# A change to a kernel

A Trainium2 kernel in raw Bass. Each change is traced through the code before it is run; then its result is given, and at the end why.

## The inputs

The reference program's inputs, by name, type and shape:

~~~text
x: float32 [16, 256, 512]
ctx_2048: float32 [16, 256, 512]
L0_attn_qkv_w: float32 [3072, 512]
L0_attn_qkv_b: float32 [3072]
L0_attn_out_w: float32 [512, 2048]
L0_attn_out_b: float32 [512]
L0_attn_sinks: float32 [32]
L0_xattn_ssm_kernel: float32 [32, 512]
L0_xattn_D: float32 [32]
L0_ffn_factors: float32 [8, 512, 512]
L0_ffn_bias: float32 [512]
~~~

## The kernel

This version passes the check below. Parts that the changes do not touch are left out, as marked.

~~~python
import math
from collections import namedtuple
from contextlib import ExitStack
import numpy as np
import concourse.bass as bass
from concourse import mybir
F32 = mybir.dt.float32
I32 = mybir.dt.int32
F32R = mybir.dt.float32r
ALU = mybir.AluOpType
ACT = mybir.ActivationFunctionType
AX = mybir.AxisListType
P = 128
B, T, D = 16, 256, 512
NT = T // P
KD = D // P
HD = 64
NKV, QM = 8, 4
NH = NKV * QM
GS = NKV // 2
NU = QM + 2
NO = GS * QM // 2
# ... lines 23 to 26 left out
CH, CD = 32, 8
RANK = 8
NPAIR = CD * (CD + 1) // 2
BG = 8
ALONE = 6
NBG = B // BG
NY = BG * NPAIR
# ... lines 34 to 36 left out
def rope_tables():
# ... lines 38 to 41 left out
    low = half * math.log(icl / (beta * 2 * math.pi)) / math.log(theta)
    high = half * math.log(icl / (alpha * 2 * math.pi)) / math.log(theta)
    ramp = np.clip((np.arange(half, dtype=np.float32) - low) / (high - low), 0.0, 1.0)
# ... lines 45 to 61 left out
class Space:
    def __init__(self, nc, ctx):
# ... lines 64 to 71 left out
        words = self.pairs + 8 * NY
        ctx.enter_context(nc.sbuf_tensor("arena", [P, words], F32))
        self.base = nc.sbuf_base - 4 * words
        self.id_sb = ctx.enter_context(nc.sbuf_tensor("id_sb", [P, P], F32))
        self.queries = self.at("queries", self.big, B, KD, T)
        self.factors = self.at("factors", self.fsum, KD, D)
        self.banks = ctx.enter_context(nc.psum_tensor("banks", [P, 2 * KD, 512], F32))
    def at(self, name, first, *dims, dt=F32):
        return self.nc.alloc_sbuf_tensor_at(name, [P, *dims], dt, offset=self.base + 4 * first)
def attention_part(nc, ctx, space, conv, mix, x, wqkv, bqk, bv, wout, bout, sinks, rope, masks, ident, factors, ssm_pad,
                   dcoef, x1_dram, q2_dram, pad_dram, x1_stored, x1t_stored, qk_done, v_done, m_ready, sin_ready, v_ready,
# ... lines 83 to 85 left out
    def sb(name, shape, dt=F32):
        return ctx.enter_context(nc.sbuf_tensor(name, shape, dt))
    def sem(name):
        return ctx.enter_context(nc.semaphore(name))
# ... lines 90 to 103 left out
    fsum, id_sb = space.factors, space.id_sb
    bqk_sb = sb("bqk_sb", [P, 2, QM + 1, 2])
# ... lines 106 to 135 left out
    through = sb("through", [P, 1])
    sP = space.banks[:, 0:GS]
    wP, pP, vP, oP = [space.banks[:, GS + i] for i in range(4)]
# ... lines 139 to 164 left out
    xt_hi = sem("xt_hi")
    xt_lo = sem("xt_lo")
# ... lines 167 to 189 left out
    def wait(eng, s, value):
        if isinstance(value, int) and value <= 0:
            return
        eng.wait_ge(s, value)
    class Body:
        def __init__(self, m, sweep, number=None):
            self.m, self.sweep, self.number = m, sweep, number
            self.first = number == 0
            self.drain = number == NM
            self.joint = number == HM
        def here(self, p, lag):
            n = p - lag
            return not (self.first and n < 0) and not (self.drain and n >= 0)
# ... lines 203 to 208 left out
        return y.sweep == 0 and not (y.number == HM - 1 and p >= 4)
    def x_after(y, p):
        return y.sweep == 0 and y.number != HM - 1
    def x_next(y, p, j):
        return p % 4 in (1, 2) and j == 0 and fresh(y, p)
    def late(y, lag, p):
        if y.number is None:
            return y.sweep == 1
        return 2 * y.number + p // 4 - lag >= B
    X1_AT = {2: 0, 4: 1}
    X1_LAST = {2: 0, 3: 1}
    def x1_here(y, p, j):
        tiles = X1_LAST if y.drain and p >= 4 else X1_AT
        return tiles.get(2 * (p % 4) + j) if late(y, 3, p) else None
    UNIT_AT = {0: 0, 1: 1, 3: 2, 5: 3, 6: 4, 7: 5}
    V_UNIT = 4
    def unit_of(p, j):
        return UNIT_AT.get(2 * (p % 4) + j)
# ... lines 227 to 232 stand in the diff
    RESIDUAL_AT = {3: 0, 7: 1}
    PARTS_AT = {1: [1], 2: [2, 3], 3: [4], 4: [5, 6], 5: [7], 7: [0]}
    def residual_tile(y, p, j):
        return None if y.first else RESIDUAL_AT.get(2 * (p % 4) + j)
    def parts_of(y, p, j):
        sl = 2 * (p % 4) + j
        if y.first and p < 7 or y.drain and p == 7 and j == 1:
            return []
        return PARTS_AT.get(sl, [])
    def split_now(y, p, j):
        k = 2 * p + j
        if y.first and k < NS - 3:
            return [(3 + k, 3 + k)]
        if y.number == HM - 1 and k in (9, 10, 12, 14, 15):
            n = (9, 10, 12, 14, 15).index(k)
            return [(NS + n, n)]
        if y.joint and k in (0, 13, 14, 15):
            n = NU - 1 if k == 0 else NU + k - 13
# ... lines 251 to 254 left out
    def split_last(y, p, j):
        k = 2 * p + j - 1
        if y.first or y.number == 1 and k < 0:
# ... lines 258 to 274 left out
    def sync(sp):
# ... lines 276 to 301 left out
        def x_save(v, s):
            sp.wait_ge(xt_lo, 2 * v + 2)
            for part, t in enumerate((xTh, xTl)):
                sp.dma_start(xt_dram[v, part], t[:, s].rearrange("p c q -> p (c q)").bitcast(F32)).then_inc(xt_saved[s], 16)
        def x_reload(y, v, s):
            wait(sp, qk_done, (QM + 1) * (v - 1))
# ... lines 308 to 332 left out
        def body(y):
            m = y.m
            if y.first:
# ... lines 336 to 341 left out
            if y.drain:
                conv.first_loads(sp)
# ... lines 344 to 374 left out
        conv.more_loads(sp)
        sp.wait_ge(x1t_evac, 2 * B)
        sp.dma_start(q2_dram[B - 1], x1T).then_inc(x1t_stored, 16)
    def tensor(pe):
        pe.wait_ge(id_in, 16)
        def x_transposes(v, t, bank=wP):
            pe.wait_ge(xn_ready, 2 * v + t + 1)
            if v == 1:
                pe.wait_ge(m_ready, 1)
            elif v > 1:
                pe.wait_ge(m_ready, (QM + 1) * (v - 1) + 2 + t)
            if v > 0:
                wait(pe, xt_lo, 2 * v + t)
            for c in range(KD):
                last = pe.transpose(bank[:, c * P:(c + 1) * P], xn[:, t, c * P:(c + 1) * P], id_sb[:])
            last.then_inc(xt_done, 1)
        def x1_transposes(r, t, roped, bank=wP):
            n = 2 * (r - B) + t
            pe.wait_ge(x1n_ready, n + 1)
            if roped is not None:
                pe.wait_ge(m_ready, roped)
                wait(pe, x1t_evac, n)
            for c in range(KD):
                last = pe.transpose(bank[:, c * P:(c + 1) * P], x1n[:, t, c * P:(c + 1) * P], id_sb[:])
            last.then_inc(x1t_done, 1)
        def unit_free(y, p, n):
            v = y.window(p)
            if v == 0:
                wait(pe, m_ready, (0, 0, 0, 2, 1, 4)[n])
# ... lines 404 to 411 stand in the diff
                wait(pe, m_ready, (QM + 1) * v)
            else:
                pe.wait_ge(m_ready, (QM + 1) * v + n)
            if n in (2, 3):
                if fresh(y, p):
                    pe.wait_ge(xt_lo, 2 * v + n + 1)
                elif late(y, 3, p):
                    pe.wait_ge(x1t_evac, 2 * (v - 3 - B) + n - 1)
        def unit(y, p, n):
            v = y.window(p)
            s = p // 4
            if n == 0:
                if y.sweep:
                    pe.wait_ge(xt_loaded[s], 32 * (y.m - HM + 1))
                else:
                    pe.wait_ge(xt_lo, 2 * v + 2)
            if (y.first or y.joint) and p < 4:
                pe.wait_ge(lo_done, NS * y.sweep + n + 1)
# ... lines 430 to 432 left out
            if n == V_UNIT:
# ... lines 434 to 446 left out
        def scores(y, p):
            v = y.window(p - 2)
            g = 8 * y.m + p - 2
            pe.wait_ge(qr_ready, (QM + 1) * v + (p - 2) % 4 + 2)
# ... lines 451 to 459 left out
        def p_transposes(y, p, j):
# ... lines 461 to 463 left out
            for a in range(2):
                for t in range(NT):
                    last = pe.transpose(pP[:, (2 * a + t) * P:(2 * a + t + 1) * P],
                                        pr[:, (2 * p + 2 + j) % 4, a, t * P:(t + 1) * P], id_sb[:])
            last.then_inc(pt_done, 1)
        def pv(y, u, j):
            h = 16 * y.m + 2 * u + j
            s = j % 2
            pe.wait_ge(pt_masked, h + 1)
            if h == 0:
                pe.wait_ge(m_ready, 3)
            pe.wait_ge(v_ready, y.window(u) + 1)
            wait(pe, ot_lo, h)
            for k in range(NT):
                for a in range(2):
                    g = 2 * j + a
                    last = pe.matmul(vP[a * HD:(a + 1) * HD, k * P:T], vv[:, (u // 4) % 2, k, g * HD:(g + 1) * HD],
                                     pT[:, s, a, 2 * k * P:2 * P + k * P], start=(k == 0), stop=(k == 1))
            last.then_inc(pv_done, 1)
        def out_projection(y, p, s):
            back = 1 if s == 0 else 2
            v = y.window(p) - back
            o = (p // 4 - back) % 2
            t, k = divmod(s, 4)
            if t == 0:
                pe.wait_ge(ot_lo, 8 * v + 2 * k + 2)
            if y.first:
                pe.wait_ge(m_ready, QM + 1)
            if y.number in (0, 1):
                pe.wait_ge(lo_done, NU + k + 1)
            if y.number in (HM, HM + 1):
                if 2 * y.number + p // 4 - back == B and t == 0:
                    pe.wait_ge(lo_done, NS + NU + k + 1)
            if k == 0:
                wait(pe, x1_ready, 2 * v + t)
            steps = [(oTh, woh), (oTl, woh), (oTh, wol)]
            for c in (2 * k, 2 * k + 1):
                for n, (a, w) in enumerate(steps):
                    last = pe.matmul(oP[:], a[:, o, c, t * P:(t + 1) * P], w[:, c, :],
                                     start=(c == 0 and n == 0), stop=(c == NO - 1 and n == 2))
            last.then_inc(out_done, 1)
        def idle_transposes(count):
            for n in range(count):
                pe.transpose(pP[:, 0:P], id_sb[:], id_sb[:])
        idle_transposes(16)
        x_transposes(0, 0)
        x_transposes(0, 1, oP)
        idle_transposes(6)
        def body(y):
            for p in range(8):
                for j in range(2):
                    if y.here(p, 3):
# ... lines 516 to 521 left out
                    if j == 0 and y.here(p, 2):
                        scores(y, p)
                    u, jj = (p - 4, 1) if j == 0 else (p - 3, 0)
                    if y.here(u, 0):
                        pv(y, u, jj)
                    if x1_here(y, p, j) is not None:
                        x1_transposes(y.window(p) - 3, x1_here(y, p, j),
                                      (QM + 1) * 2 * B if y.drain else (QM + 1) * y.window(p) + 1 + p % 4)
                    if y.drain and p == 3 and j == 1:
                        conv.first_products(pe)
# ... lines 532 to 534 left out
        conv.second_products(pe)
# ... lines 536 to 538 left out
    def scalar(act):
        def split_high(i, n):
            src, landed, count = raw_of(i)
            act.wait_ge(landed, count)
            if i >= NS and n < NU:
                if n == V_UNIT:
                    act.wait_ge(v_done, B)
                else:
                    act.wait_ge(qk_done, (QM + 1) * (B - 1) + rope_index(n) + 1)
# ... lines 548 to 550 left out
        def x_high(v, s, t, saves, bank=wP):
            act.wait_ge(xt_done, 2 * v + t + 1)
            wait(act, qk_done, (QM + 1) * (v - 1))
# ... lines 554 to 556 left out
        def bent(y, p, i, bank):
            v = y.window(p)
            s = (p // 4 + i) % 2
            act.wait_ge(qk_done, (QM + 1) * v + i + 1)
            wait(act, qr_ready, (QM + 1) * v + i - 1)
# ... lines 562 to 565 left out
        def exps(y, p, j):
            h = 16 * y.m + 2 * (p - 2) + j
            s = (2 * p + j) % 4
            act.wait_ge(masked, h + 1)
            wait(act, den_ready, h - 3)
            for a in range(2):
                for t in range(NT):
                    cols = slice(t * P, (t + 1) * P)
                    i = 2 * a + t
                    act.activation(pr[:, s, a, cols], pr[:, s, a, cols], ACT.Exp, bias=mx[:, s, i:i + 1],
                                   scale=-1.0, accum_out=ac[:, s, i:i + 1])
            act.wait_ge(sk_ready, h + 1)
            act.activation(es[:, s, :], sk[:, s, :], ACT.Exp).then_inc(es_ready, 1)
# ... lines 579 to 585 left out
            c = 2 * (u % 4) + j
            act.wait_ge(pv_done, h + 1)
            wait(act, out_done, 8 * (y.window(u) - 2) + 4 + c // 2 + 1)
            act.copy(oTh[:, (u // 4) % 2, c], vP[:, 0:T]).then_inc(ot_hi, 1)
        def x1_evac(r, t, bank=wP):
            n = 2 * (r - B) + t
            act.wait_ge(x1t_done, n + 1)
            wait(act, x1t_stored, 16 * (r - B))
            act.copy(x1T[:, :, t * P:(t + 1) * P], bank[:].rearrange("p (c n) -> p c n", c=KD)).then_inc(x1t_evac, 1)
        act.dma_start(id_sb[:], ident).then_inc(id_in, 16)
        split_high(0, 0)
        x_high(0, 0, 0, 0)
        x_high(0, 0, 1, 0, oP)
        split_high(1, 1)
        split_high(2, 2)
        act.wait_ge(rope_in, 48)
        def body(y):
            for p in range(8):
# ... lines 604 to 609 stand in the diff
                    if x_next(y, p, j):
                        x_high(y.window(p) + 1, (p // 4 + 1) % 2, p % 4 - 1, y.m + p // 4)
                    u, jj = (p - 4, 1) if j == 0 else (p - 3, 0)
                    if y.here(u, 0):
                        o_high(y, u, jj)
                    if x1_here(y, p, j) is not None:
                        x1_evac(y.window(p) - 3, x1_here(y, p, j))
# ... lines 617 to 623 stand in the diff
                            split_high(i, n)
                if y.number == 1 and p == 0:
                    act.wait_ge(tap_added, 1)
                    act.copy(tap_h[:], taps[:]).then_inc(tap_hi, 1)
                if y.drain and p in (4, 6):
                    conv.first_queries(act, p // 2 - 2)
                if y.drain and p == 4:
                    mix.factors_high(act)
        bodies(body)
        for t in range(NT):
            x1_evac(2 * B - 1, t, sP[:, 2 + t])
    def gpsimd(pool):
        pool.memset(mhalf[:], -0.5).then_inc(mhalf_set, 1)
        pool.wait_ge(mhalf_set, 1)
        def power(src, dst, ready, done, n):
            pool.wait_ge(ready, n)
            pool.tensor_tensor(dst[:], src[:], mhalf[:], ALU.pow).then_inc(done, 1)
        def rotate(y, p, i):
# ... lines 642 to 644 left out
            pool.wait_ge(bent_ready, (QM + 1) * v + i + 1)
            if y.first and p == 0 and i == 0:
                pool.wait_ge(rope_in, 48)
            pool.tensor_tensor(m2[:, s], m2[:, s], rope_sb[:, 1 if i == 0 else 0, 1:3], ALU.mult).then_inc(sin_ready, 1)
            pool.wait_ge(sin_ready, (QM + 1) * v + i + 1)
            pool.wait_ge(m_ready, (QM + 1) * v + i + 1)
# ... lines 651 to 655 left out
                dst = qT[:, (i - 1) % 2]
            pool.tensor_tensor(dst, m1[:, s], m2[:, s], ALU.add).then_inc(qr_ready, 1)
        def sinks_shifted(y, p, j):
            h = 16 * y.m + 2 * (p - 2) + j
            s = (2 * p + j) % 4
            sweep = 0 if y.joint and p < 2 else y.sweep
            head = NH // 2 * sweep + GS * ((p - 2) % 4) + 2 * j
            pool.wait_ge(masked, h + 1)
            pool.tensor_tensor(sk[:, s, :].rearrange("p (a t) -> p a t", a=2), mx[:, s, :].rearrange("p (a t) -> p a t", a=2),
                               sink_sb[:, head:head + 2].unsqueeze(2).broadcast_to([P, 2, NT]), ALU.add).then_inc(sk_ready, 1)
        power(veps, rstd, ve_ready, rstd_ready, 1)
        power(veps, rstd, ve_ready, rstd_ready, 2)
        def split_low(i, n):
            src, _, _ = raw_of(i)
            pool.wait_ge(lo_done, i)
            pool.wait_ge(hi_done, i + 1)
            pool.tensor_tensor(placed(n, wl, wol), src, placed(n, wh, woh).bitcast(F32), ALU.subtract).then_inc(lo_done, 1)
        def body(y):
# ... lines 674 to 679 stand in the diff
                        pool.wait_ge(xb_landed, 16 * (y.window(p) - 1))
# ... lines 681 to 687 stand in the diff
                    for i, n in split_now(y, p, j):
                        if y.first and n >= NU:
                            split_low(i, n)
                    if p % 4 == 3 and j == 0 and x_after(y, p):
                        power(veps, rstd, ve_ready, rstd_ready, y.window(p) + 3)
                    if p % 4 == 0 and j == 0 and late(y, 3, p):
                        power(ve2, rs2, ve2_ready, rs2_ready, y.window(p) - 3 - B + 1)
                if y.number == 1:
                    if p > 0:
                        pool.wait_ge(f_in, 16 * p)
                        pool.dma_start(fsum[:], factors[p], accum_op=ALU.add, max_dma_last_dim=4 * D).then_inc(f_in, 16)
                    else:
                        pool.dma_start(fsum[:], factors[0]).then_inc(f_in, 16)
                if y.drain and p in (2, 3):
                    conv.first_pairs(pool, p - 2)
                if y.first and p == 7:
                    pool.wait_ge(tap_in, 32)
                    pool.tensor_tensor(taps[:, P - 1:P], taps[:, P - 1:P], through[:], ALU.add).then_inc(tap_added, 1)
# ... lines 706 to 710 left out
    def vector(dve):
# ... lines 712 to 720 left out
        def layernorm_end(dst, src, mvv, rs, done, t):
            dve.tensor_scalar(dst[:, t, :], src[:, t, :], mvv[:, t, 0:1], rs[:, t:t + 1],
                              ALU.subtract, ALU.mult).then_inc(done, 1)
# ... lines 724 to 733 left out
        def x_low(v, s, t, bank=wP):
            dve.wait_ge(xt_hi, 2 * v + t + 1)
            dve.tensor_tensor(xTl[:, s, :, t * P:(t + 1) * P], bank[:].rearrange("p (c n) -> p c n", c=KD),
                              xTh[:, s, :, t * P:(t + 1) * P].bitcast(F32), ALU.subtract).then_inc(xt_lo, 1)
# ... lines 738 to 741 left out
        def turned(y, p, i, bank):
# ... lines 743 to 746 left out
            wait_apart(dve, passed, (bent_ready, (QM + 1) * v + i + 1), (qr_ready, (QM + 1) * v + i - 1))
            for half in range(2):
                last = dve.scalar_tensor_tensor(m1[:, s, half], bank[:, half * T:(half + 1) * T], bias[:, half:half + 1],
                                                tab[:, 0], ALU.add, ALU.mult)
            last.then_inc(m_ready, 1)
        def v_evac(y, p):
# ... lines 753 to 755 left out
            dve.tensor_tensor(vv[:, p // 4], wP[:].rearrange("p (t n) -> p t n", t=NT),
                              bv_sb[:, y.sweep].unsqueeze(1).broadcast_to([P, NT, GS * HD]), ALU.add).then_inc(v_ready, 1)
        def mask_min(y, p, j):
            h = 16 * y.m + 2 * (p - 2) + j
            s = (2 * p + j) % 4
            pair = slice(2 * j, 2 * j + 2)
            wait_apart(dve, passed, (mask_landed, 16), (s_done, 8 * y.m + p - 1), (pt_done, h - 3), (es_ready, h - 3))
            dve.copy_predicated(sP[:, pair, 2 * P:3 * P], mask_sb[:, 0:P].bitcast(I32).unsqueeze(1).broadcast_to([P, 2, P]),
                                sP[:, pair, P:2 * P]).then_inc(merged, 1)
            for t in range(NT):
                if t:
                    wait_apart(dve, passed, (merged, h + 1))
                for a in range(2):
                    last = dve.tensor_tensor_reduce(pr[:, s, a, t * P:(t + 1) * P], sP[:, 2 * j + a, 2 * t * P:(2 * t + 1) * P],
                                                    mask_sb[:, t * P:(t + 1) * P], 1.0, 3.0e38, ALU.add, ALU.min,
                                                    mx[:, s, 2 * a + t:2 * a + t + 1])
            last.then_inc(masked, 1)
        def divide(y, u, j):
# ... lines 774 to 781 left out
            dve.tensor_tensor(quarters, quarters, rden[:, s].unsqueeze(2).broadcast_to([P, 2 * NT, P]), ALU.mult).then_inc(pn_ready, 1)
        def mask_transposed(y, p, j):
# ... lines 784 to 787 left out
            dve.tensor_tensor(pT[:, j, :, P:SK].rearrange("p a (u q) -> p a u q", u=2),
                              src.unsqueeze(2).broadcast_to([P, 2, 2, P]),
                              mask_sb[:, 2 * P:4 * P].rearrange("p (u q) -> p u q", u=2).unsqueeze(1).broadcast_to([P, 2, 2, P]),
                              ALU.mult).then_inc(pt_masked, 1)
# ... lines 792 to 797 left out
        def residual(y, p, t):
# ... lines 799 to 806 left out
            dve.tensor_tensor(x1[:, t, :], oP[:], xb[:, t, :], ALU.add).then_inc(x1_ready, 1)
# ... lines 808 to 820 left out
            ln1_end(0, t)
        split_low(0, 0)
        x_low(0, 0, 0)
        x_low(0, 0, 1, oP)
        split_low(1, 1)
        for t in range(NT):
            ln1_stats(1, t)
        split_low(2, 2)
        for t in range(NT):
            ln1_end(1, t)
        dve.wait_ge(rope_in, 48)
        def body(y):
            for p in range(8):
                for j in range(2):
                    for i, n in split_last(y, p, j):
                        split_low(i, n)
                    if y.drain and p == 5 and j == 1:
                        conv.first_sums(dve)
# ... lines 839 to 844 stand in the diff
                        mask_transposed(y, p, j)
                    n = unit_of(p, j)
                    early = 2 * (p % 4) + j in (1, 3) and not fresh(y, p) and not y.drain
                    if early:
                        mask_min(y, p, j)
                    if n is not None and not y.drain:
                        if y.first and n == V_UNIT and p < 4:
                            dve.wait_ge(c_in, 16 * NCONST)
                        if n == V_UNIT:
                            v_evac(y, p)
                        else:
# ... lines 856 to 862 stand in the diff
                        o_low(y, u, jj)
                    sl = 2 * (p % 4) + j
                    if sl in (4, 6) and x_after(y, p):
                        ln1_stats(y.window(p) + 2, (sl - 4) // 2)
                    if sl in (0, 1) and fresh(y, p) and not (y.first and p == 0):
                        ln1_end(y.window(p) + 1, sl)
                    if sl == 4 and late(y, 2, p):
                        ln2_stats(y.window(p) - 2, 0)
                    if sl == 0 and late(y, 3, p):
                        ln2_stats(y.window(p) - 3, 1)
                    if sl in (1, 2) and late(y, 3, p):
                        ln2_end(y.window(p) - 3, sl - 1)
                    if y.first:
                        for i, n in split_now(y, p, j):
                            if n < NU:
                                split_low(i, n)
                if y.drain and p >= 4:
                    mix.factors_low(dve, p - 4)
# ... lines 881 to 885 left out
def conv_part(nc, ctx, space, ctx_in, pad_dram, q2_dram, x1t_stored, qk_done, v_done, m_ready, sin_ready, v_ready, qr_ready,
              masked, pt_masked, ot_lo, out_done, x1_ready, x1t_evac, tap_out, one_added, res_ready, res_placed):
    def sem(name):
        return ctx.enter_context(nc.semaphore(name))
    kk = space.at("kk", space.tables, 2, KD, 12, BG)
    tap = space.at("tap", space.tables + 2 * KD * 12 * BG, 2, D)
    kv = space.at("kv", space.moving, 2, KD, NY)
    qs = space.at("qs", space.moving + 2304, 2, KD, 12, BG)
    res = space.at("res", space.moving + 3072, 2, KD, CD * BG)
    terms = space.at("terms", space.moving + 5632, 2, KD, 5 * 8 * BG)
    tap_hi = space.at("conv_tap_hi", space.probs, 2, D, dt=F32R)
    tap_lo = space.at("conv_tap_lo", space.probs + 2 * D, 2, D, dt=F32R)
    kv_hi = space.at("kv_hi", space.pairs, 2, 2, NY, dt=F32R)
    kv_lo = space.at("kv_lo", space.pairs + 4 * NY, 2, 2, NY, dt=F32R)
# ... lines 900 to 913 left out
    terms_ready = sem("terms_ready")
    three_added = sem("three_added")
    two_added = sem("two_added")
    NCU = NBG * CH
    NQK, NV = 2 * B * (QM + 1), 2 * B
# ... lines 919 to 923 left out
    finished = [max(u for u in range(NCU) if order[u][0] == bg) + 1 for bg in range(NBG)]
    def where(u):
        return order[u][0], order[u][1], u % 2
    def split(u):
        return ALONE <= u < NCU - ALONE
# ... lines 929 to 931 left out
    def diagonals(i, h, columns):
        return bass.AP(tensor=pad_dram.tensor, offset=(i * CH + h) * PADW, ap=[[1, P], [1, columns]])
    def wait(eng, s, value):
        if value > 0:
            eng.wait_ge(s, value)
# ... lines 937 to 959 left out
    def load_queries(sp, b):
        sp.wait_ge(x1t_stored, 16 * (b + 1))
        sp.dma_start(big[:, b], q2_dram[b]).then_inc(q_landed[b // BG], 16)
    def first_loads(sp):
        sp.wait_ge(tap_out, 48)
        sp.wait_ge(m_ready, NQK)
        sp.wait_ge(sin_ready, NQK)
        sp.wait_ge(v_ready, NV)
# ... lines 968 to 970 left out
        for b in range(BG + BG // 2):
# ... lines 972 to 975 left out
    def sync(sp):
        load_taps(sp, 3)
        for u in range(4, NCU):
# ... lines 979 to 983 left out
    def contexts(u):
        k0 = kk[:, u % 2, :, 0:8, :].rearrange("p c i b -> p c (i b)")
        row = k0.ap[1][0]
        def later(first, apart, count, half):
            c = 2 * half if half is not None else 0
            n = KD if half is None else 2
            return bass.AP(tensor=k0.tensor, offset=k0.offset + c * row + first * BG,
                           ap=[list(k0.ap[0]), [row, n], [BG, count], [1, 8 * BG]])
        return k0, later
    def pairs(pool, u):
# ... lines 994 to 996 left out
        n = 8 * BG
        k0, later = contexts(u)
        pool.tensor_tensor(kv[:, s, :, 0:4 * n].rearrange("p c (d n) -> p c d n", d=4),
                           k0.unsqueeze(2).broadcast_to([P, KD, 4, n]), later(0, 1, 4, None), ALU.mult)
        pool.tensor_tensor(kv[:, s, :, 4 * n:NY],
                           kk[:, s, :, 0:4, :].rearrange("p c i b -> p c (i b)"),
                           kk[:, s, :, 4:8, :].rearrange("p c i b -> p c (i b)"), ALU.mult).then_inc(kv_ready, 1)
    def unequal_pairs(pool, u, half):
# ... lines 1005 to 1008 left out
        n = 8 * BG
        k0, later = contexts(u)
        pool.tensor_tensor(kv[:, s, c, n:4 * n].rearrange("p c (d n) -> p c d n", d=3),
                           k0[:, c].unsqueeze(2).broadcast_to([P, 2, 3, n]), later(1, 1, 3, half), ALU.mult)
        pool.tensor_tensor(kv[:, s, c, 4 * n:NY],
                           kk[:, s, c, 0:4, :].rearrange("p c i b -> p c (i b)"),
                           kk[:, s, c, 4:8, :].rearrange("p c i b -> p c (i b)"),
                           ALU.mult).then_inc(kv_ready if half else kv_first_ready, 1)
    def equal_pairs(act, u, half):
# ... lines 1018 to 1024 left out
        last = act.activation(kv[:, s, c, 0:8 * BG], kk[:, s, c, 0:8, :].rearrange("p c i b -> p c (i b)"), ACT.Square)
# ... lines 1026 to 1040 left out
    def last_sum(pool, u):
        n, s = CD * BG, u % 2
# ... lines 1043 to 1045 left out
    def gpsimd(pool):
        for u in range(NCU):
# ... lines 1048 to 1050 left out
            elif u + 2 < NCU:
# ... lines 1052 to 1056 left out
    def last_result(pool):
        last_sum(pool, NCU - 1)
    def fetch(act, u):
        bg, h, s = where(u)
        wait_apart(act, conv_passed, (q_landed[bg], 16 * BG), (terms_ready, u - 1))
        mine = big[:, bg * BG:(bg + 1) * BG, :, :]
        act.copy(qs[:, s, :, 0:8, :], mine[:, :, :, h * CD:h * CD + 8].rearrange("p b c i -> p c i b"))
        act.copy(qs[:, s, :, 8:12, :], mine[:, :, :, h * CD:h * CD + 4].rearrange("p b c i -> p c i b")).then_inc(qs_ready, 1)
    def place(act, u):
        bg, h, s = where(u)
        wait_apart(act, conv_passed, (q_landed[bg], 16 * BG), (res_ready, u + 1))
        act.copy(big[:, bg * BG:(bg + 1) * BG, :, h * CD:h * CD + CD].rearrange("p b c i -> p c i b"),
                 res[:, s].rearrange("p c (i b) -> p c i b", i=CD)).then_inc(res_placed, 1)
# ... lines 1070 to 1073 left out
    def scalar(act):
        for u in range(NCU):
            if 1 <= u < NCU - 1:
# ... lines 1077 to 1081 left out
    def last_place(act):
        place(act, NCU - 1)
    def products(pe, u):
# ... lines 1085 to 1092 left out
        for c in range(KD):
# ... lines 1094 to 1097 left out
            for d in range(c + 1):
                block = slice(d * P, (d + 1) * P)
                if c - d < 2 and split(u):
                    for n, (a, b) in enumerate([(tap_hi, kv_hi), (tap_hi, kv_lo), (tap_lo, kv_hi)]):
                        last = pe.matmul(y[:, s, c, 0:NY], a[:, k, block], b[:, s, c - d], start=(d == 0 and n == 0),
                                         stop=(d == c and n == 2))
                else:
                    last = pe.matmul(y[:, s, c, 0:NY], tap[:, k, block], kv[:, s, c - d, :],
                                     start=(d == 0), stop=(d == c))
        last.then_inc(conv_done, 1)
    def first_products(pe):
        pe.wait_ge(masked, 8 * NV)
        products(pe, 0)
    def second_products(pe):
        pe.wait_ge(x1t_evac, 2 * B - 2)
        pe.wait_ge(pt_masked, 8 * NV)
        pe.wait_ge(ot_lo, 8 * NV)
        products(pe, 1)
# ... lines 1116 to 1133 stand in the diff
        dve.wait_ge(qs_ready, u + 1)
        wait(dve, res_ready, u - 1)
        dve.wait_ge(conv_done, u + 1)
        yy = y[:, s, :, 0:NY]
        q0 = qs[:, s, :, 0:8, :].rearrange("p c i b -> p c (i b)")
        tt = terms[:, s]
        rows = list(tt.ap[0])
        row = [5 * n, KD]
        def at(first, *dims):
            return bass.AP(tensor=tt.tensor, offset=tt.offset + first, ap=[rows, row, *dims])
        dve.tensor_tensor(at(0, [n + BG, 4], [1, n]), yy[:, :, 0:4 * n].rearrange("p c (d n) -> p c d n", d=4),
                          q0.unsqueeze(2).broadcast_to([P, KD, 4, n]), ALU.mult)
# ... lines 1146 to 1151 stand in the diff
        dve.wait_ge(terms_ready, u + 1)
        dve.tensor_tensor(y[:, s, :, 0:3 * n], tt[:, :, 0:3 * n], y[:, s, :, NY:NY + 3 * n],
                          ALU.add).then_inc(three_added, 1)
        dve.wait_ge(three_added, u + 1)
        dve.tensor_tensor(tt[:, :, 0:2 * n], tt[:, :, 3 * n:5 * n], y[:, s, :, 0:2 * n],
                          ALU.add).then_inc(two_added, 1)
        dve.wait_ge(two_added, u + 1)
        dve.tensor_tensor(tt[:, :, 2 * n:3 * n], tt[:, :, 0:n], y[:, s, :, 2 * n:3 * n],
                          ALU.add).then_inc(one_added, 1)
    def first_sums(dve):
        unit_terms(dve, 0)
        unit_sums(dve, 0)
    def vector(dve):
# ... lines 1165 to 1179 stand in the diff
        return ctx.enter_context(nc.sbuf_tensor(name, shape, F32))
    def sem(name):
        return ctx.enter_context(nc.semaphore(name))
    big = space.queries
    fsum = space.factors
    fl = space.at("fl", space.fsum, KD, D, dt=F32R)
    fh = space.at("fh", space.moving + 3584, KD, D, dt=F32R)
    xr = space.at("xr", space.outer, 2, NT, D)
    x2 = space.at("x2", space.outer + 2048, NT, D)
    x2b = space.at("x2b", space.outer + 3072, 4, D)
    xn3 = space.at("xn3", space.outer + 5120, NT, D)
    nTh = space.at("nTh", space.outer + 6144, NT, KD, P, dt=F32R)
    nTl = space.at("nTl", space.outer + 7168, NT, KD, P, dt=F32R)
    fin = space.at("fin", space.outer + 8192, NT, D)
    bias3 = space.at("bias3", space.outer + 9216, D)
    st3 = sb("st3", [P, NT, 6])
    mv3 = sb("mv3", [P, NT, 2])
    ve3 = sb("ve3", [P, NT])
# ... lines 1198 to 1201 left out
    aP, nP, fP = [[space.banks[:, 2 * i + t] for t in range(NT)] for i in range(3)]
# ... lines 1203 to 1222 left out
    def wait(eng, s, value):
        if value > 0:
            eng.wait_ge(s, value)
    def has(v, lag):
        return 0 <= v - lag < NV
    def factors_high(act):
        act.wait_ge(f_in, 16 * RANK)
        act.wait_ge(qk_done, 2 * B * (QM + 1))
        act.wait_ge(qr_ready, 2 * B * (QM + 1))
# ... lines 1232 to 1239 left out
        for b in range(B):
            wait(sp, x2_ready, 2 * b - 2)
            sp.dma_start(xr[:, b % 2], x1_dram[b].rearrange("(t p) d -> p t d", p=P)).then_inc(xr_landed[b % 2], 16)
            if b == 0:
                sp.dma_start(bias3[:], bias.partition_broadcast(P)).then_inc(bias_in, 16)
    def scalar(act):
        def evac(v, t):
            act.wait_ge(n_done, v + 1)
            wait(act, f_done, v - 1)
            act.copy(nTh[:, t], nP[t].rearrange("p (c n) -> p c n", c=KD)).then_inc(n_hi, 1)
        def normalise(v, t):
            act.wait_ge(shift3_ready, v + 1)
            wait(act, n_done, v - 1)
            act.activation(xn3[:, t], x2[:, t], ACT.Identity, bias=shift3[:, t:t + 1],
                           scale=rs3[:, t:t + 1]).then_inc(xn3_ready, 1)
        def store(v, t):
            act.wait_ge(fin_ready, v + 1)
            act.dma_start(rows[v], fin[:, t]).then_inc(stored[t], 16)
# ... lines 1258 to 1271 stand in the diff
            act.wait_ge(stored[t], 8 * NV)
    def gpsimd(pool):
        pool.memset(mhalf3[:], -0.5).then_inc(half_set, 1)
        pool.wait_ge(half_set, 1)
        pool.wait_ge(bias_in, 16)
        for v in range(NV):
            t = v % 2
            pool.wait_ge(ve3_ready, v + 1)
            pool.tensor_tensor(rs3[:, t:t + 1], ve3[:, t:t + 1], mhalf3[:, t:t + 1], ALU.pow).then_inc(rs3_ready, 1)
            pool.wait_ge(rs3_ready, v + 1)
            pool.tensor_tensor(shift3[:, t:t + 1], nmean3[:, t:t + 1], rs3[:, t:t + 1], ALU.mult).then_inc(shift3_ready, 1)
            wait(pool, fin_ready, v - 3)
            pool.tensor_tensor(x2b[:, v % 4], x2[:, t], bias3[:], ALU.add).then_inc(x2b_ready, 1)
            if v == 1:
                conv.last_result(pool)
    def tensor(pe):
        for v in range(NV + 3):
            t, b = v % 2, v // 2
            if has(v, 0):
                if v < 2:
                    pe.wait_ge(one_added, NBG * CH - 1)
                pe.wait_ge(res_placed, conv.finished[b // BG])
                wait(pe, x2_ready, v - 1)
# ... lines 1295 to 1303 stand in the diff
                for c in range(KD):
                    last = pe.transpose(nP[t][:, c * P:(c + 1) * P], xn3[:, t, c * P:(c + 1) * P], space.id_sb[:])
                last.then_inc(n_done, 1)
            if has(v, 3):
                pe.wait_ge(n_lo, v - 2)
                if v == 3:
                    pe.wait_ge(f_lo, KD)
                    pe.wait_ge(one_added, NBG * CH)
                wait(pe, fin_ready, v - 4)
                for c in range(KD):
                    for n, (a, f) in enumerate([(nTh, fh), (nTl, fh), (nTh, fl)]):
                        last = pe.matmul(fP[1 - t], a[:, 1 - t, c, :], f[:, c, :], start=(c == 0 and n == 0), stop=(c == KD - 1 and n == 2))
                last.then_inc(f_done, 1)
    def vector(dve):
        def front(v):
            t, m = v % 2, v // 2 % 2
            dve.wait_ge(xr_landed[m], 16 * (v // 4 + 1))
            dve.wait_ge(a_done, v + 1)
            wait(dve, x2b_ready, v - 1)
            wait(dve, xn3_ready, v - 1)
            dve.tensor_tensor(x2[:, t], aP[t], xr[:, m, t], ALU.add).then_inc(x2_ready, 1)
            dve.wait_ge(x2_ready, v + 1)
            dve.bn_stats(st3[:, t], x2[:, t]).then_inc(chain3, 1)
            wait_apart(dve, mix_passed, (chain3, 2 * v + 1))
            dve.bn_aggr(mv3[:, t], st3[:, t]).then_inc(chain3, 1)
            dve.wait_ge(chain3, 2 * v + 2)
            dve.tensor_scalar(nmean3[:, t:t + 1], mv3[:, t, 0:1], -1.0, None, ALU.mult)
            dve.tensor_scalar(ve3[:, t:t + 1], mv3[:, t, 1:2], EPS, None, ALU.add).then_inc(ve3_ready, 1)
        def low(v):
            t = v % 2
            dve.wait_ge(n_hi, v + 1)
            dve.tensor_tensor(nTl[:, t], nP[t].rearrange("p (c n) -> p c n", c=KD),
# ... lines 1336 to 1357 stand in the diff
def decoder_layer(nc, x, ctxt, wqkv, bqk, bv, wout, bout, sinks, ssm_pad, dcoef, factors, bias, rope, masks, ident, out):
    x1_dram = nc.dram_tensor("x1_rows", [B, T, D], F32).ap()
    q2_dram = nc.dram_tensor("q2_cols", [B, P, KD, T], F32).ap()
    pad_dram = nc.dram_tensor("padded_taps", [3, P, TW], F32).ap()
    with ExitStack() as ctx:
        def sem(name):
            return ctx.enter_context(nc.semaphore(name))
        space = Space(nc, ctx)
        x1_stored = sem("x1_stored")
        x1t_stored = sem("x1t_stored")
        qk_done = sem("qk_done")
        v_done = sem("v_done")
        m_ready = sem("m_ready")
        sin_ready = sem("sin_ready")
        v_ready = sem("v_ready")
        qr_ready = sem("qr_ready")
        masked = sem("masked")
        pt_masked = sem("pt_masked")
# ... lines 1376 to 1384 left out
        conv = conv_part(nc, ctx, space, ctxt, pad_dram, q2_dram, x1t_stored, qk_done, v_done, m_ready, sin_ready, v_ready,
                         qr_ready, masked, pt_masked, ot_lo, out_done, x1_ready, x1t_evac, tap_out, one_added, res_ready, res_placed)
        mix = mix_part(nc, ctx, space, conv, x1_dram, bias, out, x1_stored, out_done, qk_done, qr_ready, f_in, one_added, res_placed)
        attention = attention_part(nc, ctx, space, conv, mix, x, wqkv, bqk, bv, wout, bout, sinks, rope, masks, ident, factors,
                                   ssm_pad, dcoef, x1_dram, q2_dram, pad_dram, x1_stored, x1t_stored, qk_done, v_done, m_ready,
                                   sin_ready, v_ready, qr_ready, masked, pt_masked, ot_lo, out_done, x1_ready, x1t_evac, f_in,
# ... lines 1391 to 1393 left out
        def _(sp):
            attention.sync(sp)
            conv.sync(sp)
            mix.sync(sp)
        @block.tensor
        def _(pe):
            attention.tensor(pe)
            conv.tensor(pe)
            mix.tensor(pe)
        @block.scalar
        def _(act):
            attention.scalar(act)
            conv.scalar(act)
            mix.scalar(act)
        @block.gpsimd
        def _(pool):
            attention.gpsimd(pool)
            conv.gpsimd(pool)
            mix.gpsimd(pool)
        @block.vector
        def _(dve):
            attention.vector(dve)
            conv.vector(dve)
            mix.vector(dve)
def layout(inputs):
# ... lines 1419 to 1425 left out
    wqk = halves(wq[:nq], wq[nq:nq + nk]).reshape(2, QM + 1, 2 * P, D)
    wv = wq[nq + nk:].reshape(2, 1, GS * HD, D)
    w = np.concatenate([wqk[:, 0:QM], wv, wqk[:, QM:]], axis=1)
    bqk = halves(bq[:nq], bq[nq:nq + nk]).reshape(2, QM + 1, 2, P)
    wo = a["L0_attn_out_w"].reshape(D, 2, 2, 2, QM, HD).transpose(1, 4, 2, 3, 5, 0)
    wo = wo.reshape(2, NO // 2, 2, P, D).transpose(0, 1, 3, 2, 4)
    sinks = a["L0_attn_sinks"].reshape(2, GS, QM).transpose(0, 2, 1)
    c = a["ctx_2048"].reshape(NBG, BG, CH, CD, KD, P)[..., ::-1].transpose(0, 2, 5, 4, 3, 1)
# ... lines 1434 to 1462 left out
~~~

## The check

Each version is built for the chip and then run in the instruction-level simulator with its race detector on. The run must end, and the outputs must be finite and agree with the reference within bounds. A version can fail by a data race, a semaphore race, a deadlock, NaN or inf, wrong values, a read of memory that it has not written, or a refusal by the build. The simulator fills memory that was never written with NaN and refuses most reads of bytes that still belong to an earlier tile.

## Change 1, to the kernel above

~~~diff
--- before.py
+++ after.py
@@ -227,6 +227,8 @@
     def unit_bank(y, p, n):
         if y.first and p < 4 and n == 2:
             return vP
+        if y.first and p >= 4 and n in (1, 3, 5):
+            return oP
         return oP if y.first and p < 4 and n not in (0, V_UNIT) else wP
     def rope_index(n):
         return n if n < V_UNIT else n - 1
@@ -404,8 +406,13 @@
                 if n == V_UNIT:
                     pe.wait_ge(xt_lo, 4)
                 return
-            if v == 1 and n == 0:
-                pe.wait_ge(v_ready, 1)
+            if v == 1:
+                if n == 0:
+                    pe.wait_ge(v_ready, 1)
+                wait(pe, m_ready, QM + 1 + (0, 0, 1, 2, 3, 4)[n])
+                if n == V_UNIT:
+                    pe.wait_ge(xt_lo, 6)
+                return
             if n == 5:
                 pe.wait_ge(v_ready, v + 1)
             elif n == 0:
@@ -604,6 +611,9 @@
                 for j in range(2):
                     if y.here(p, 3):
                         p_evac(y, p, j)
+                    ahead = y.first and p >= 3 and j == 1
+                    if ahead:
+                        exps(y, p, j)
                     n = unit_of(p, j)
                     if n is not None and n != V_UNIT and not y.drain:
                         bent(y, p, rope_index(n), unit_bank(y, p, n))
@@ -617,7 +627,7 @@
                     if not y.first:
                         for i, n in split_now(y, p, j):
                             split_high(i, n)
-                    if y.here(p, 2):
+                    if y.here(p, 2) and not ahead:
                         exps(y, p, j)
                     if y.first:
                         for i, n in split_now(y, p, j):
@@ -674,6 +684,9 @@
             for p in range(8):
                 for j in range(2):
                     n = unit_of(p, j)
+                    ahead = y.first and p >= 3 and j == 1
+                    if ahead:
+                        sinks_shifted(y, p, j)
                     if n is not None and n != V_UNIT and not y.drain:
                         rotate(y, p, rope_index(n))
                     if p % 4 == 1 and j == 0 and not y.first and not late(y, 2, p):
@@ -681,7 +694,7 @@
                         for t in range(NT):
                             last = pool.tensor_tensor(xb[:, t, :], xb[:, t, :], bo_sb[:], ALU.add)
                         last.then_inc(xb_ready, 1)
-                    if y.here(p, 2):
+                    if y.here(p, 2) and not ahead:
                         if y.first and p == 2 and j == 0:
                             pool.wait_ge(c_in, 16 * NCONST)
                         sinks_shifted(y, p, j)
@@ -839,6 +852,9 @@
                     if residual_tile(y, p, j) is not None:
                         residual(y, p, residual_tile(y, p, j))
                     u, jj = (p - 3, 1) if j == 0 else (p - 2, 0)
+                    ahead = y.first and p >= 3 and j == 1
+                    if ahead:
+                        mask_min(y, p, j)
                     if y.here(u, 0):
                         divide(y, u, jj)
                     if y.here(p, 3):
@@ -856,7 +872,7 @@
                             turned(y, p, rope_index(n), unit_bank(y, p, n))
                     if x_next(y, p, j):
                         x_low(y.window(p) + 1, (p // 4 + 1) % 2, p % 4 - 1)
-                    if y.here(p, 2) and not early:
+                    if y.here(p, 2) and not early and not ahead:
                         mask_min(y, p, j)
                     u, jj = (p - 4, 1) if j == 0 else (p - 3, 0)
                     if y.here(u, 0):
@@ -1116,18 +1132,7 @@
     def tensor(pe):
         for u in range(2, NCU):
             products(pe, u)
-    def shifted_terms(dve, u):
-        n, s = CD * BG, u % 2
-        yy = y[:, s, :, 0:NY]
-        qd = qs[:, s, :, 1:2, :]
-        shifted = bass.AP(tensor=qd.tensor, offset=qd.offset, ap=[list(qd.ap[0]), [12 * BG, KD], [BG, 3], [1, n]])
-        dve.tensor_tensor(y[:, s, :, NY:NY + 3 * n].rearrange("p c (d n) -> p c d n", d=3),
-                          yy[:, :, n:4 * n].rearrange("p c (d n) -> p c d n", d=3),
-                          shifted, ALU.mult).then_inc(terms_ready, 1)
     def unit_terms(dve, u):
-        direct_terms(dve, u)
-        shifted_terms(dve, u)
-    def direct_terms(dve, u):
         n, s = CD * BG, u % 2
         if u == 0:
             dve.wait_ge(qr_ready, NQK)
@@ -1146,6 +1151,11 @@
         dve.tensor_tensor(at(4 * n + 4 * BG, [1, 4 * BG]), yy[:, :, 4 * n:NY], q0[:, :, 0:4 * BG], ALU.mult)
         dve.tensor_tensor(at(n, [n + BG, 4], [1, BG]), yy[:, :, 4 * n:NY].rearrange("p c (a b) -> p c a b", a=4),
                           qs[:, s, :, 4:8, :], ALU.mult)
+        qd = qs[:, s, :, 1:2, :]
+        shifted = bass.AP(tensor=qd.tensor, offset=qd.offset, ap=[list(qd.ap[0]), [12 * BG, KD], [BG, 3], [1, n]])
+        dve.tensor_tensor(y[:, s, :, NY:NY + 3 * n].rearrange("p c (d n) -> p c d n", d=3),
+                          yy[:, :, n:4 * n].rearrange("p c (d n) -> p c d n", d=3),
+                          shifted, ALU.mult).then_inc(terms_ready, 1)
     def unit_sums(dve, u):
         n, s = CD * BG, u % 2
         tt = terms[:, s]
@@ -1165,15 +1175,13 @@
         for u in range(1, NCU - 1):
             unit_terms(dve, u)
             unit_sums(dve, u)
-        direct_terms(dve, NCU - 1)
-    def last_terms(dve):
-        shifted_terms(dve, NCU - 1)
+        unit_terms(dve, NCU - 1)
     def last_sums(dve):
         unit_sums(dve, NCU - 1)
     Conv = namedtuple("Conv", "first_loads more_loads first_pairs first_queries first_products second_products first_sums "
-                              "last_terms last_sums last_result last_place finished sync tensor scalar gpsimd vector")
+                              "last_sums last_result last_place finished sync tensor scalar gpsimd vector")
     return Conv(first_loads, more_loads, first_pairs, first_queries, first_products, second_products, first_sums,
-                last_terms, last_sums, last_result, last_place, finished, sync, tensor, scalar, gpsimd, vector)
+                last_sums, last_result, last_place, finished, sync, tensor, scalar, gpsimd, vector)
 def mix_part(nc, ctx, space, conv, x1_dram, bias, out, x1_stored, out_done, qk_done, qr_ready, f_in, one_added, res_placed):
     NV = B * NT
     def sb(name, shape):
@@ -1258,14 +1266,12 @@
         rows = out.rearrange("b (t p) d -> (b t) p d", p=P)
         for v in range(NV + 4):
             t = v % 2
-            if has(v, 2) and v != 3:
+            if has(v, 2):
                 evac(v - 2, t)
             if v == 2:
-                evac(1, 1)
+                conv.last_place(act)
             if has(v, 0):
                 normalise(v, t)
-            if v == 2:
-                conv.last_place(act)
             if has(v, 4):
                 store(v - 4, t)
         for t in range(NT):
@@ -1295,9 +1301,6 @@
                 for c in range(KD):
                     last = pe.transpose(aP[t][:, c * P:(c + 1) * P], big[:, b, c, t * P:(t + 1) * P], space.id_sb[:])
                 last.then_inc(a_done, 1)
-            if v in (1, 2):
-                for n in range(16):
-                    pe.transpose(nP[0][:, 0:P], space.id_sb[:], space.id_sb[:])
             if has(v, 2):
                 pe.wait_ge(xn3_ready, v - 1)
                 wait(pe, n_lo, v - 3)
@@ -1336,22 +1339,18 @@
                               nTh[:, t].bitcast(F32), ALU.subtract).then_inc(n_lo, 1)
         for v in range(NV + 4):
             t = v % 2
-            if v == 1:
-                conv.last_terms(dve)
             if v == 2:
                 conv.last_sums(dve)
                 low(0)
             if has(v, 0):
                 front(v)
-            if v == 2:
-                low(1)
             if has(v, 4):
                 dve.wait_ge(f_done, v - 3)
                 dve.wait_ge(x2b_ready, v - 3)
                 wait(dve, stored[t], 8 * (v - 4 - t))
                 dve.scalar_tensor_tensor(fin[:, t], fP[t], 1.0 / math.sqrt(RANK), x2b[:, v % 4],
                                          ALU.mult, ALU.add).then_inc(fin_ready, 1)
-            if has(v, 2) and v > 3:
+            if has(v, 2) and v > 2:
                 low(v - 2)
     Mix = namedtuple("Mix", "factors_high factors_low sync tensor scalar gpsimd vector")
     return Mix(factors_high, factors_low, sync, tensor, scalar, gpsimd, vector)
~~~

### Trace

1. Hunks in order.
 - `unit_bank`: in the first body with p >= 4, n = 1, 3, 5 move from `wP` to `oP`.
 - `unit_free`: a new v == 1 branch with `m_ready` 5 + (0,0,1,2,3,4)[n], and `xt_lo` 6 for V, then `return`.
 - scalar, gpsimd and vector bodies: for p >= 3, j == 1 of the first body, `exps`, `sinks_shifted` and `mask_min` move earlier (`pr`, `mx`, `sk`, `sP`).
 - conv: `shifted_terms` is folded into `unit_terms`, and `last_terms` is removed.
 - mix scalar: `evac(1, 1)` returns to v == 3, and `last_place` comes before `normalise(2)`.
 - mix tensor: the idle transposes into `nP[0]` are removed.
 - mix vector: `low(1)` moves to the end of v == 3.

2. Slots of window 1 (p = 4..7, sl = 2*(p%4)+j): n0 at 0, n1 at 1, n2 at 3, n3 at 5, V at 6, n5 at 7. `x_next` puts transposes of x for window 2 at sl 2 and sl 4, into the default bank `wP`. The new banks are n0 `wP`, n1 `oP`, n2 `wP`, n3 `oP`, V `wP`, n5 `oP`. `m_ready` stands at 5 after window 0 and rises to 6, 7, 8, 9, 10 as n0, n1, n2, n3, n5 are evacuated.

3. Are n0 and n1 safe? n0 waits `v_ready` 1 and `m_ready` 5, and `unit` adds `xt_lo` 4, so the earlier `wP` users are out. n1 waits `m_ready` 5, which includes the `turned` of window 0's n5 in `oP`. `turned` itself waits `bent_ready`, so the ACT read is covered too.

4. n2, at p = 5, j = 1. Before it, at p = 5, j = 0, PE runs `x_transposes(2, 0)` into `wP`, after `m_ready` 7 and `xt_lo` 4. ACT `x_high` reads `wP` into `xTh`; then DVE `x_low` reads `bank[:]` and raises `xt_lo` to 5. Does n2 wait for 5? The old path reached `if n in (2, 3): if fresh(y, p): pe.wait_ge(xt_lo, 2 * v + n + 1)`, which is 5 for v = 1, n = 2. The new branch waits `m_ready` 6 and returns before that line; only V still has an `xt_lo` wait there. `fresh` holds (sweep 0, number 0), so the transposes are there.

5. Could another PE wait between the two stand in?
 - `scores(5)` waits `qr_ready` 5, which belongs to window 0.
 - `pv` for u = 1, jj = 1 is h = 3: `pt_masked` 4, `v_ready` 1, `ot_lo` 3, all counts for heads handled before this slot's `x_low`.
 - `unit` waits on `xt_lo` only for n = 0, and on `lo_done` only for p < 4.
 - `p_transposes(5, 1)` has its waits left out. The products it needs come from `divide` of h = 5, which DVE issues at p = 5, j = 0 ahead of `x_low`, and the preceding `p_evac` is ahead of `x_high` on ACT. Neither producer follows the reads of `wP`.
 The Trainium skill states that engines run in parallel unless a semaphore stands between them. So the n2 matmuls write `wP` with nothing ordering them after the ACT and DVE reads. The two can also meet in one bank and quadrant, which its PSUM page calls a collision.

6. `x_transposes(2, 1)` waits `m_ready` 8 and `xt_lo` 5, so n2 is out of `wP`. V waits `m_ready` 8 and `xt_lo` 6, so both x tiles are out. n3 in `oP` waits `m_ready` 7, so n1 is out. n5 in `oP` waits `m_ready` 9, so n3 is out. These close.

7. `oP` also holds the output projection. `parts_of` gives nothing in the first body for p < 7; at p = 7, j = 1, sl 7 gives `[0]`. So `out_projection(y, 7, 0)` runs in the same slot as n5: back 1, v = 0, k = 0. Its waits are `ot_lo` 2, `m_ready` QM + 1 = 5 and `lo_done` NU + 1 = 7. Is n5 out by then? That needs `m_ready` 10. The preceding `pv` (u = 4, jj = 0, h = 8) waits `pt_masked` 9, `v_ready` 2 and `ot_lo` 8. On DVE these come at p = 7, j = 0 or before, ahead of n5's `turned` at j = 1. The calls of `unit` and `out_projection` stand in left-out lines. If n5 is first, the projection overwrites `oP` while `bent` and `turned` may still read it. If the projection is first, n5's start destroys its partial sum. Under either order the bank is shared wrongly; before the change n5 lay in `wP`.

8. The moved `mask_min`: h = 2p-3, so it needs `pt_done` 2p-6 and `es_ready` 2p-6. At p = 3 both are 0; at p = 7 they are 8, meaning heads 0..7. Those transposes end at p = 6, j = 1, and their exps earlier still. `s_done` p - 1 comes from `scores` at j = 0. `exps` waits `den_ready` 2p-6, served in earlier slots by what is printed. `sinks_shifted` waits `masked` h + 1, which follows `es_ready` h - 3 and so frees the `sk` slot. No cycle appears.

9. conv: the merged `unit_terms` issues the same two halves in sequence, with `terms_ready` still incremented once per unit. Unit 63 works in s = 1. mix's first `aP` writes wait `one_added` 63, so unit 62 is finished; `fP` waits 64.

10. mix: at v = 2 ACT does `evac(0, 0)`, then `last_place`, which needs `res_ready` 64 from Pool after its v = 1 pass; that follows `one_added` 64 from DVE `last_sums` at v = 2. DVE then runs `low(0)`, which needs `n_hi` 1 from the evac already issued. At v = 3 `evac(1, 1)` precedes `normalise(3)`, and `low(1)` follows `front(3)`; PE at v = 3 asks `n_lo` 1, given by `low(0)`. The removed idle transposes carried no waits or increments. This runs through.

11. Weighing: two unordered sharings of PSUM banks. The earlier is n2 over the x tile in `wP` at p = 5, from the `xt_lo` 5 wait lost by the early return; the later is n5 against the projection in `oP` at p = 7. Neither depends on an unusual schedule for a detector that checks ordering. The forecast is a data race, first on `wP`; wrong values would come only behind it.

Verdict before the run: it fails with a data race (chance of passing: 3 in 100).

### Result

The version failed with a data race.

~~~text
PsumBankConflict: PSUM bank conflict (core 0): PE WRITE(banks) and the earlier Activation READ(banks) both use PSUM bank 4, partitions 0-31, and nothing orders them: the earlier instruction is Activation instruction #68 and engine PE is only synchronized with Activation instructions through #67.
Prior Instruction I-16182 : ACT TensorCopy wait:S[xt_saved0]>=32 out=[dt.float32r@xTh_77_set:[[2048, 128], [256, 4], [1, 128]]] in=[dt.float32@banks_set+2048:[[4096, 128], [1, 512]]]  update:S[xt_hi]++1
Current Instruction I-1217 :  PE Matmult wait:S[m_ready]>=6 out=[dt.float32@banks_set+2048:[[4096, 128], [1, 256]]] in=[dt.float32r@xTh_77_set+1024:[[2048, 128], [1, 256]], dt.float32r@wh_71_set+2048:[[6144, 128], [1, 128]]] start_tensor_calc=True stop_tensor_calc=False tile_size=(128, 128) tile_position=(0, 0) 
~~~

## Trying a fix

Step 4 found it: bank 4 is `wP`, Activation #68 the x tile's read, and the Matmult waiting `m_ready` 6 is n2, lacking `xt_lo` 5. Step 7's `oP` sharing needs mending too: n5 returns to `wP` behind `v_ready` 2, safe in either call order, and the projection waits for n3.

~~~diff
--- before.py
+++ after.py
@@ -228,5 +228,5 @@
         if y.first and p < 4 and n == 2:
             return vP
-        if y.first and p >= 4 and n in (1, 3, 5):
+        if y.first and p >= 4 and n in (1, 3):
             return oP
         return oP if y.first and p < 4 and n not in (0, V_UNIT) else wP
@@ -411,4 +411,8 @@
                     pe.wait_ge(v_ready, 1)
                 wait(pe, m_ready, QM + 1 + (0, 0, 1, 2, 3, 4)[n])
+                if n == 2:
+                    pe.wait_ge(xt_lo, 5)
+                if n == 5:
+                    pe.wait_ge(v_ready, 2)
                 if n == V_UNIT:
                     pe.wait_ge(xt_lo, 6)
@@ -496,5 +500,5 @@
                 pe.wait_ge(ot_lo, 8 * v + 2 * k + 2)
             if y.first:
-                pe.wait_ge(m_ready, QM + 1)
+                pe.wait_ge(m_ready, 2 * (QM + 1) - 1)
             if y.number in (0, 1):
                 pe.wait_ge(lo_done, NU + k + 1)
~~~

`xt_lo` 5 follows both reads of the x tile and comes from slot p = 5, j = 0, before n2. `v_ready` 2 frees `wP` for n5, and `m_ready` 9 marks n3 out of `oP` before the projection; both counts come from earlier work, so no cycle appears. The left-out waits around the moved `exps` and `mask_min`, and the reordered tail of the mix, remain the chief risk. Chance of passing: 85 in 100.

The patched version passed the check.

The run confirms that all three hunks together pass; none was tested alone, and the patched version was not run on a chip. The patch cures the `wP` fault by restoring order. It gives up one bank move, unit 5 into `oP`, and with it the chance to start before V is evacuated. The projection's `m_ready` 9 adds nothing if unit 5 is issued first, since unit 5 already waits for 9; that call order is left out.

## Why change 1 failed

Two engines on one PSUM bank and quadrant need an order between them. The rule comes from the Trainium skill's PSUM page, and the check enforces it. Before the change `pe.wait_ge(xt_lo, 2 * v + n + 1)` gave it for unit 2, and unit 5 lay in `wP`, away from the projection.

That page reports that a TensorE write meeting a ScalarE read raises an error and mostly returns wrong data, so the result on a chip can be wrong too.

The trace in hindsight. The forecast was right. Step 4 decided it, naming the lost `xt_lo` 5 wait and the bank. Step 5 rested partly on the left-out waits of `p_transposes`, and steps 4 and 7 on left-out call sites; the message settles step 5's doubt, since no other wait covered the read.

Step 7's second fault, unit 5 against the projection in `oP`, was never shown by a run, because the first race stopped the check. The patched version removes it together with the first, so its pass does not prove that fault separately. The closures of steps 8 to 10 agree with the simulator pass.

To carry over. When a special-case branch that returns early is added to a function of waits, list every wait below the return that the case used to reach, and check each for the banks the case still shares.
